# A change to a kernel

A Trainium2 kernel in raw Bass. Each change is traced through the code before it is run; then its result is given, and at the end why.

## The inputs

From the reference program:

~~~python
kernel_name = 'mk_seq_preln_d1_jaxref_r8_848b58'
~~~

The reference program's inputs, by name, type and shape:

~~~text
L0_attn_x: float32 [4, 512, 128]
L0_attn_Wq: float32 [128, 128]
L0_attn_bq: float32 [128]
L0_attn_Wk: float32 [128, 128]
L0_attn_bk: float32 [128]
L0_attn_Wv: float32 [128, 128]
L0_attn_bv: float32 [128]
L0_attn_Wp: float32 [128, 128]
L0_attn_bp: float32 [128]
L0_attn_Wo: float32 [128, 128]
L0_attn_bo: float32 [128]
L0_attn_u: float32 [1, 16, 1, 8]
L0_attn_v: float32 [1, 16, 1, 8]
L0_ffn_Wqkv: float32 [6, 128, 3072]
L0_ffn_q_scale: float32 [6, 64]
L0_ffn_k_scale: float32 [6, 64]
L0_ffn_Wo: float32 [6, 1024, 128]
L0_ffn_ln_g: float32 [6, 128]
L0_ffn_ln_b: float32 [6, 128]
L0_ffn_W1: float32 [6, 128, 682]
L0_ffn_b1: float32 [6, 682]
L0_ffn_W2: float32 [6, 341, 128]
L0_ffn_b2: float32 [6, 128]
~~~

## The kernel

This version passes the check below. Parts that the changes do not touch are left out, as marked.

~~~python
from contextlib import ExitStack
import concourse.bass as bass
from concourse import mybir
F32, BF16, I32 = mybir.dt.float32, mybir.dt.bfloat16, mybir.dt.int32
ALU, ACT, AX = mybir.AluOpType, mybir.ActivationFunctionType, mybir.AxisListType
P = 128
D = 128
BATCH, SEQ = 4, 512
SEQT = SEQ // P
TILES = BATCH * SEQT
EPS = 1e-5
H0, DP = 16, 8
# ... lines 13 to 15 left out
DEPTH, HEADS, DH, W = 6, 16, 64, 32
INNER = HEADS * DH
PAIRS = HEADS // 2
W2 = 2 * W
WT = P // W
DFF = int(D * 4 * 2 / 3)
FCH = 3
FW = -(-DFF // FCH)
QK_SCALE = 8.0
NORM_FLOOR = 1e-24
# ... lines 26 to 36 stand in the diff
        GROUPS = DEPTH * BATCH
        NT = SEQT * GROUPS
        wqkv = sb("wqkv", [P, 2, 3 * INNER])
        wo = sb("wo", [P, 2, PAIRS, D])
        w1 = sb("w1", [P, 2, 2 * FCH * FW])
        w2 = sb("w2", [FW, 2, FCH, D])
        b1 = sb("b1", [FW, 2, 2 * FCH])
# ... lines 44 to 55 stand in the diff
        roped = sb("roped", [P, 2, INNER])
        ss = sb("ss", [P, 2 * HEADS])
        rnorm = sb("rnorm", [P, 2 * HEADS])
        newton = sb("newton", [P, 2 * HEADS])
        power = sb("power", [P, SEQT])
        eps = sb("eps", [P, SEQT])
# ... lines 62 to 77 left out
        xnT = sb("xnT", [P, SEQ])
        gelu = sb("gelu", [FW, 2, SEQ])
        hT = sb("hT", [FW, FCH, SEQ])
# ... lines 81 to 87 stand in the diff
                 "o_turned oT_copied y_made y_added stats_made b2_added var_made var_eps rstd_made ropes_made "
# ... lines 89 to 95 stand in the diff
                 "KT": ("kT_copied",), "S": ("scores_taken",), "PT": ("p_copied",), "O": ("o_copied",), "OT": ("oT_copied",),
                 "H": ("gelu_made", "h_ready"), "XT": ("xT_copied",), "XN": ("xnT_copied",), "XS": ("xn_made",), "Y": ("y_added",),
                 "F": ("x_done",)}
        ONE = ("XT", "XN", "XS", "Y", "F")
        def room(kind, c=0):
            return ROOM[kind + str(c)] if kind == "H" else ROOM[kind]
# ... lines 102 to 107 stand in the diff
        def live(t):
            return 0 <= t < NT
        def lives(g):
            return 0 <= g < GROUPS
# ... lines 112 to 118 stand in the diff
        def _(sp):
# ... lines 120 to 128 stand in the diff
                for dst, src in loads:
                    sp.dma_start(dst, src).then_inc(s["weights"], 16)
            def windows(t):
                if live(t):
                    p = t % 2
                    sp.wait_ge(s["v_copied"], t + 1)
                    at_least(sp, s["o_summed"], t - 1)
                    for r in range(2):
                        sp.dma_start(vwin[W2 * r:W2 * r + W, p, 0, :], v[P - W:P, 1 - p, r, :]).then_inc(tail[p], 16)
                    for win in range(WT):
                        for r in range(2):
                            rows = v[W * win:W * win + W, p, r, :]
# ... lines 141 to 150 stand in the diff
                    load_layer(n // (SEQT * BATCH) + 1)
        @block.gpsimd
# ... lines 153 to 185 stand in the diff
                        scale = qkscale[:, layer % 2, n:n + 1, :].broadcast_to([P, SEQT * 2, DH])
                        nc.gpsimd.tensor_tensor(ropes[:, layer % 2, n, :, :], rope[:, n, :, :], scale,
                                                ALU.mult).then_inc(s["ropes_made"], 1)
            def add(n, t):
# ... lines 190 to 198 left out
            def norms(t):
                if live(t):
# ... lines 201 to 204 left out
                    done = t * (4 * NEWTON)
# ... lines 206 to 209 left out
                    for turn in range(NEWTON):
# ... lines 211 to 218 left out
                        last = turn == NEWTON - 1
                        nc.gpsimd.tensor_tensor(rnorm[:, :], rnorm[:, :], newton[:, :], ALU.mult
                                                ).then_inc(s["rnorm_made" if last else "newtoned"], 1)
            def scale(n, t):
                if live(t):
# ... lines 224 to 228 left out
                    nc.gpsimd.tensor_tensor(whole, whole, norm, ALU.mult).then_inc(s[name + "_roped"], 1)
            def deviations(g):
                if lives(g):
                    pool.wait_ge(s["var_made"], SEQT * (g + 1))
                    at_least(pool, s["xn_made"], g)
                    nc.gpsimd.tensor_tensor(rstd[:, :], meanvar[:, :, 1], eps[:, :], ALU.add).then_inc(s["var_eps"], 1)
                    pool.wait_ge(s["var_eps"], g + 1)
                    nc.gpsimd.tensor_tensor(rstd[:, :], rstd[:, :], power[:, :], ALU.pow).then_inc(s["rstd_made"], 1)
            def add_b2(g):
                if lives(g):
                    tiles = x[:, g % BATCH * SEQT:(g % BATCH + 1) * SEQT, :]
# ... lines 240 to 245 stand in the diff
                if step == 1:
                    deviations(g - 2)
                if step == 2:
                    add_b2(g - 2)
                add(0, n - 2)
                add(1, n - 2)
# ... lines 252 to 257 stand in the diff
        def _(act):
            def square(n, t):
                if live(t):
                    name = "qk"[n]
# ... lines 262 to 265 left out
            def copy_x(t):
                if live(t):
                    act.wait_ge(s["x_turned"], t + 1)
# ... lines 269 to 315 left out
            def copy_xn(g):
                if lives(g):
# ... lines 318 to 320 left out
                    nc.scalar.activation(xnT[:, :], bank("XN"), ACT.Identity, scale=of[:, 0:1],
                                         bias=of[:, 1:2]).then_inc(s["xnT_copied"], 1)
# ... lines 323 to 331 left out
            def gelus(g, c):
                if lives(g):
                    n = FCH * g + c
                    act.wait_ge(s["h_made"], n + 1)
# ... lines 336 to 341 stand in the diff
                copy_k(n - 2)
                if step == 0:
                    normalise(g - 2)
# ... lines 345 to 357 left out
        def _(pe):
            holder = {}
            def view(kind, c=0):
                return bank(kind) if kind in ONE else ring[:, room(kind, c), :, :]
            def take(kind, at, c=0):
# ... lines 363 to 365 left out
                    for name in FREED[held]:
                        pe.wait_ge(s[name], (before + 1) * (2 if held == "XT" else 1))
                holder[r] = (kind, FCH * at + c if kind == "H" else at)
# ... lines 369 to 376 stand in the diff
                if live(t):
                    pe.wait_ge(s["xT_copied"], 2 * (t + 1))
                    weights_in(pe, t)
                    out = take(kind, t)
                    at = "QKV".index(kind) * INNER
                    for half in range(2):
                        last = nc.tensor.matmul(out[:, half, :], xT[:, t % SEQT * P:(t % SEQT + 1) * P],
                                                wqkv[:, layer_of(t), at + half * 512:at + (half + 1) * 512], start=True, stop=True)
                    last.then_inc(s[kind.lower() + "_made"], 1)
            def turn_qk(n, t):
                if live(t):
# ... lines 388 to 390 left out
                    for j in range(PAIRS):
                        last = nc.tensor.transpose(out[:, j * P:(j + 1) * P], roped[:, n, j * P:(j + 1) * P], ident[:, :])
# ... lines 393 to 426 left out
            def attend(t, half):
                if live(t):
# ... lines 429 to 435 left out
                    for j in range(half * PAIRS // 2, (half + 1) * PAIRS // 2):
                        for win in range(WT):
                            for r in range(2):
                                rows = slice(r * DH, (r + 1) * DH)
                                last = nc.tensor.matmul(out[W * win:W * win + W, r, j * DH:(j + 1) * DH],
                                                        pT[rows, j, W * win:W * win + W],
                                                        vwin[rows, p, win, j * DH:(j + 1) * DH], start=True, stop=True)
                    if half == 1:
                        last.then_inc(s["o_summed"], 1)
            def turn_o(t):
                if live(t):
                    pe.wait_ge(s["o_copied"], t + 1)
                    out = take("OT", t).rearrange("p b c -> p (b c)")
                    for j in range(PAIRS):
                        last = nc.tensor.transpose(out[:, j * P:(j + 1) * P],
                                                   attended[:, j, :, :].rearrange("p r e -> p (r e)"), ident[:, :])
                    last.then_inc(s["o_turned"], 1)
# ... lines 453 to 458 stand in the diff
                                                stop=j == PAIRS - 1)
                    last.then_inc(s["y_made"], 1)
            def shift(g):
# ... lines 462 to 469 left out
            def turn_xn(g):
                if lives(g):
                    pe.wait_ge(s["xn_made"], g + 1)
                    out = take("XN", g)
                    for tile in range(SEQT):
                        last = nc.tensor.transpose(out[:, tile * P:(tile + 1) * P], xn[:, tile, :], ident[:, :])
                    last.then_inc(s["xn_turned"], 1)
            def hidden(g, c):
                if lives(g):
                    pe.wait_ge(s["xnT_copied"], g + 1)
                    out = take("H", g, c)
                    for half, part in enumerate((FCH + c, c)):
                        last = nc.tensor.matmul(out[0:FW, half, :], w1[:, layer_of(SEQT * g), part * FW:(part + 1) * FW],
                                                xnT[:, :], start=True, stop=True)
                    last.then_inc(s["h_made"], 1)
            def project_ffn(g):
                if lives(g):
                    pe.wait_ge(s["h_ready"], FCH * (g + 1))
                    out = take("F", g)
                    for tile in range(SEQT):
                        for c in range(FCH):
# ... lines 491 to 498 stand in the diff
                if step == 3:
                    shift(g - 1)
                project("K", n)
# ... lines 502 to 522 left out
        def _(dve):
# ... lines 524 to 606 left out
            def add_ffn(g):
                if lives(g):
                    tiles = x[:, g % BATCH * SEQT:(g % BATCH + 1) * SEQT, :]
                    dve.wait_ge(s["f_made"], g + 1)
# ... lines 611 to 617 stand in the diff
                take_max(n - 2)
                take_scores(n - 2)
# ... lines 620 to 633 left out
                    gate(g - 2, 2)
                if step == 2:
# ... lines 636 to 642 stand in the diff
        meanvar = ctx.enter_context(nc.sbuf_tensor(name + "_meanvar", [P, TILES, 2], F32))
        rstd = ctx.enter_context(nc.sbuf_tensor(name + "_rstd", [P, TILES], F32))
        power = ctx.enter_context(nc.sbuf_tensor(name + "_power", [P, TILES], F32))
        stats_made, var_made, var_eps, power_made, rstd_made, normed = (
            ctx.enter_context(nc.semaphore(f"{name}_{n}"))
            for n in ("stats_made", "var_made", "var_eps", "power_made", "rstd_made", "normed"))
        with nc.Block() as block:
            @block.vector
            def _(dve):
                for t in range(TILES):
                    nc.vector.bn_stats(stats[:, t, :], src[:, t, :]).then_inc(stats_made, 1)
                dve.wait_ge(stats_made, TILES)
                for t in range(TILES):
                    nc.vector.bn_aggr(meanvar[:, t, :], stats[:, t, :]).then_inc(var_made, 1)
                dve.wait_ge(var_made, TILES)
                nc.vector.tensor_scalar(rstd[:, :], meanvar[:, :, 1], EPS, None, ALU.add).then_inc(var_eps, 1)
                dve.wait_ge(rstd_made, 1)
                for t in range(TILES):
                    nc.vector.tensor_scalar(dst[:, t, :], src[:, t, :], meanvar[:, t, 0:1], rstd[:, t:t + 1],
                                            ALU.subtract, ALU.mult).then_inc(normed, 1)
                dve.wait_ge(normed, TILES)
            @block.gpsimd
            def _(pool):
                nc.gpsimd.memset(power[:, :], -0.5).then_inc(power_made, 1)
# ... lines 667 to 673 stand in the diff
        def sem(name):
            return ctx.enter_context(nc.semaphore("a_" + name))
# ... lines 676 to 687 stand in the diff
        posm = sb("posm", [P, VARS, S])
        with ExitStack() as first:
            def sb1(name, shape):
                return first.enter_context(nc.sbuf_tensor(name, shape, F32))
            def sem1(name):
                return first.enter_context(nc.semaphore("p_" + name))
            xnT = sb1("xnT_a", [P, TILES * P])
# ... lines 695 to 712 stand in the diff
                    def project(n, b, bank, signal):
                        nc.tensor.matmul(ps[:, bank, :], wproj[:, n, :], xnT[:, b * S:(b + 1) * S],
                                         start=True, stop=True).then_inc(signal, 1)
                    pe.wait_ge(s["loaded"], LOADS)
                    nc.tensor.transpose(ps[:, 4, 0:D], wpT[:, :], ident[:, :]).then_inc(s["wp_turned"], 1)
                    for t in range(TILES):
                        nc.tensor.transpose(ps[:, t // 4, (t % 4) * P:(t % 4 + 1) * P], attn[:, t, :],
                                            ident[:, :]).then_inc(s["turned"], 1)
                    pe.wait_ge(s["wp_copied"], 1)
                    nc.tensor.matmul(ps[:, 5, :], wp[:, :], table[:, :], start=True, stop=True).then_inc(s["pos_made"], 1)
                    for b in range(BATCH):
                        pe.wait_ge(s["copied"], b + 1)
                        at_least(pe, s["q_read"], 2 * (b - 1))
                        project(0, b, 6 + b % 2, s["q_made"])
                        if b == 1:
                            pe.wait_ge(s["pos_read"], VARS)
                        at_least(pe, s["k_read"], VARS * (b - 1))
                        project(1, b, 4 + b % 2, s["k_made"])
                    for t in range(TILES):
                        nc.tensor.matmul(ps[:, t // 4, (t % 4) * D:(t % 4 + 1) * D], xnT[:, t * P:(t + 1) * P],
                                         wproj[:, 2, :], start=True, stop=True).then_inc(s["v_made"], 1)
                @block.scalar
                def _(act):
                    for b in range(BATCH):
                        act.wait_ge(s["turned"], 4 * (b + 1))
                        nc.scalar.copy(xnT[:, b * S:(b + 1) * S], ps[:, b, :]).then_inc(s["copied"], 1)
                    act.wait_ge(s["biases"], 3)
                    act.wait_ge(s["pos_made"], 1)
                    for a in range(VARS):
                        nc.scalar.activation(posm[:, a, :], ps[:, 5, :], ACT.Identity, scale=extra[:, a:a + 1],
                                             bias=extra[:, 4 + a:5 + a]).then_inc(s["pos_read"], 1)
                    for b in range(BATCH):
                        act.wait_ge(s["q_made"], b + 1)
                        for dst, bias in ((qvT, 9), (quT, 8)):
                            nc.scalar.activation(dst[:, b * S:(b + 1) * S].rearrange("c (i p) -> c i p", p=P),
                                                 ps[:, 6 + b % 2, :].rearrange("c (p i) -> c i p", i=STEPS), ACT.Identity,
                                                 bias=extra[:, bias:bias + 1]).then_inc(s["q_read"], 1)
                @block.vector
                def _(dve):
                    dve.wait_ge(s["loaded"], LOADS)
                    nc.vector.tensor_reduce(extra[:, 0:VARS], ident[:, :].rearrange("p (g a d) -> p a g d", a=VARS, d=DP), AX.XY,
                                            ALU.add).then_inc(s["mask_made"], 1)
                    nc.vector.tensor_tensor(extra[:, 8:9], cols[:, 0:1], cols[:, 2:3], ALU.add).then_inc(s["biases"], 1)
                    nc.vector.tensor_tensor(extra[:, 9:10], cols[:, 0:1], cols[:, 3:4], ALU.add).then_inc(s["biases"], 1)
                    dve.wait_ge(s["mask_made"], 1)
                    nc.vector.tensor_tensor(extra[:, 4:8], extra[:, 0:4], cols[:, 4:5].broadcast_to([P, VARS]),
                                            ALU.mult).then_inc(s["biases"], 1)
                    dve.wait_ge(s["wp_turned"], 1)
                    nc.vector.tensor_copy(wp[:, :], ps[:, 4, 0:D]).then_inc(s["wp_copied"], 1)
                    for b in range(BATCH):
                        dve.wait_ge(s["k_made"], b + 1)
                        for a in range(VARS):
                            nc.vector.tensor_scalar(kTm[:, a, b * S:(b + 1) * S], ps[:, 4 + b % 2, :], cols[:, 1:2],
                                                    extra[:, a:a + 1], ALU.add, ALU.mult).then_inc(s["k_read"], 1)
                    dve.wait_ge(s["cleared"], 1)
                    for b in range(BATCH):
                        dve.wait_ge(s["v_made"], 4 * (b + 1))
                        for t in range(4 * b, 4 * b + 4):
# ... lines 771 to 777 stand in the diff
                    nc.gpsimd.memset(vaug[:, :, :, :], 0.0).then_inc(s["filled"], 1)
                    pool.wait_ge(s["filled"], 1)
                    nc.gpsimd.memset(vaug[:, :, :, DP:DP + 1], 1.0).then_inc(s["cleared"], 1)
        with ExitStack() as second:
            def sb2(name, shape):
                return second.enter_context(nc.sbuf_tensor(name, shape, F32))
# ... lines 784 to 796 left out
            ps = second.enter_context(nc.psum_tensor("ps_b", [P, 8, 512], F32))
            names = ("zeroed blank w_made w_copied c_made c_taken scaled p_turned p_ready o_summed o_copied o_turned inv_made "
                     "o_done").split()
            s = {n: sem(n) for n in names}
            written = [sem(f"written{n}") for n in range(NW)]
            read = [sem(f"read{n}") for n in range(NR)]
            flat = scratch.rearrange("n s c -> n (s c)")
            def of(r):
                return r // (2 * STEPS), r % STEPS, r // STEPS % 2 * 2
            def place(pair):
                return FIRST_KEPT + pair % KEPT * 2
            def in_slot(slots, n):
                return 16 * (n // len(slots) + 1)
# ... lines 810 to 815 stand in the diff
                        if n // 2 >= KEPT:
                            for done in range((n // 2 - KEPT) * 2, (n // 2 - KEPT) * 2 + 2):
                                sp.wait_ge(read[done % NR], in_slot(read, done))
                        rows_of = scratch[place(n // 2):place(n // 2) + 2, :, :].rearrange("h (p i) c -> p h i c", i=STEPS)
                        sp.dma_start(rows_of[:, :, i:i + 2, :].rearrange("p h i c -> p h (i c)"),
                                     wrows[:, n % NW, :, :, :].rearrange("p h i c -> p h (i c)")).then_inc(written[n % NW], 16)
                @block.tensor
                def _(pe):
# ... lines 824 to 874 left out
                def _(dve):
                    nc.vector.memset(wrows[:, :, :, :, 0:1], 0.0).then_inc(s["zeroed"], 1)
                    nc.vector.memset(ps[:, 6, :], 0.0).then_inc(s["blank"], 1)
                    for c in range(ROUNDS + 6):
# ... lines 879 to 888 left out
                        if c % 2 and 0 < m <= UNITS * STEPS and m % STEPS == 0:
# ... lines 890 to 893 left out
                            nc.vector.reciprocal(inv[:, :, :, :], o[:, :, :, :, DP]).then_inc(s["inv_made"], 1)
                            dve.wait_ge(s["inv_made"], n + 1)
                            heads = attn[:, b * STEPS:(b + 1) * STEPS, :].rearrange("p t (g a d) -> p t g a d", a=VARS, d=DP)
                            for f in range(2):
                                ins = nc.vector.tensor_tensor(heads[:, :, 2 * f:2 * f + 2, a, :], o[:, f, :, :, 0:DP],
                                                              inv[:, f, :, :].unsqueeze(3).broadcast_to([P, STEPS, 2, DP]),
                                                              ALU.mult)
                            ins.then_inc(s["o_done"], 1)
# ... lines 902 to 907 stand in the diff
                            nc.gpsimd.tensor_scalar(less[:, c % 2, k, :], less[:, c % 2, k, :], -1.0, lowest[:, c % 2, k:k + 1],
                                                    ALU.mult, ALU.add).then_inc(s["scaled"], 1)
                @block.scalar
                def _(act):
                    act.wait_ge(s["zeroed"], 1)
                    for r in range(ROUNDS + LAG + 6):
# ... lines 914 to 921 left out
                        if r % 2 == 0 and 0 <= n < ROUNDS // 2:
# ... lines 923 to 926 left out
                            src = flat[place(n // 2):place(n // 2) + 2, S:(S + 1) * S].rearrange("h (p i t) -> p h i t", i=STEPS, t=S)
                            act.dma_start(shifted[:, n % NR, :, :, :].rearrange("p h i t -> p h (i t)"),
                                          src[:, :, i:i + 2, :].rearrange("p h i t -> p h (i t)")).then_inc(read[n % NR], 16)
                        t = c - 1
                        if 0 <= t < ROUNDS:
                            at_least(act, s["o_summed"], t // 2 - 1)
                            for k in range(2):
                                act.wait_ge(s["p_turned"], 2 * t + k + 1)
                                nc.scalar.activation(pT[:, t // 2 % 2, t % 2 * 2 + k, :], ps[:, 4 + k, :], ACT.Exp
                                                     ).then_inc(s["p_ready"], 1)
                        m = (c - 3) // 2
                        if c % 2 and 0 <= m < UNITS * STEPS and m % STEPS == STEPS - 1:
                            n = m // STEPS
# ... lines 940 to 991 stand in the diff
                nc.vector.tensor_tensor(x[:, :, :], x[:, :, :], x1[:, :, :], ALU.add).then_inc(added, 1)
            @block.sync
            def _(sp):
                sp.wait_ge(added, 1)
                sp.dma_start(out.rearrange("b s d -> (b s) d").rearrange(tiled, p=P), x[:, :, :]).then_inc(stored, 16)
                sp.wait_ge(stored, 16)
def attention_layout(a):
# ... lines 999 to 1002 left out
    fcols = [np.concatenate([np.sin((col + off) * freq[:, None]), np.cos((col + off) * freq[:, None])]) for off in (SEQ, 0)]
    i, j = np.arange(P)[:, None], np.arange(P + 1)[None, :]
    wp = a["Wp"].reshape(D, H0, DP).transpose(1, 2, 0)
    cols = np.zeros((P, 8), np.float32)
# ... lines 1007 to 1021 left out
    w1 = np.zeros((DEPTH, D, 2, FCH * FW), np.float32)
    w1[:, :, :, :DFF] = f["W1"].reshape(DEPTH, D, 2, DFF)
    b1 = np.zeros((DEPTH, 2, FCH * FW), np.float32)
    b1[:, :, :DFF] = f["b1"].reshape(DEPTH, 2, DFF)
    w2 = np.zeros((DEPTH, FCH * FW, D), np.float32)
# ... lines 1027 to 1030 left out
    base = (half + 0.4 * DH) / (1.4 * DH)
    scale = np.concatenate([base[None, :] ** ((t - SEQ // 2) / (W // 2))[:, None]] * 2, -1)
    sign = np.where(np.arange(DH) < DH // 2, 1.0, -1.0)
    rope = np.empty((P, 2, SEQT * 2, DH), np.float32)
    for n, sc in enumerate((scale, 1.0 / scale)):
        for part, table in enumerate((np.cos(freqs) * sc, np.sin(freqs) * sc * sign)):
# ... lines 1037 to 1062 left out
    x_in = declare("in_x", np.asarray(inputs["L0_attn_x"]))
# ... lines 1064 to 1069 left out
~~~

## The check

Each version is built for the chip and then run in the instruction-level simulator with its race detector on. The run must end, and the outputs must be finite and agree with the reference within bounds. A version can fail by a data race, a semaphore race, a deadlock, NaN or inf, wrong values, a read of memory that it has not written, or a refusal by the build. The simulator fills memory that was never written with NaN and refuses most reads of bytes that still belong to an earlier tile.

## Change 1, to the kernel above

~~~diff
--- before.py
+++ after.py
@@ -26,11 +26,11 @@
 MASKED = -1e30
 FIRST_BITS = float(0x5f3759df)
 NEWTON = 3
-READY = 4 + 2 * 2 * WT + 5
+TABLES = 2 + 2 * 2 * WT + 5
 def at_least(eng, sem, count):
     if count > 0:
         eng.wait_ge(sem, count)
-def local_layers(nc, x, w):
+def local_layers(nc, x_in, x1, x, w, kept):
     with ExitStack() as ctx:
         def sb(name, shape, dt=F32):
             return ctx.enter_context(nc.sbuf_tensor(name, shape, dt))
@@ -44,12 +44,11 @@
         ln = sb("ln", [P, 2, 2])
         b2 = sb("b2", [P, 2, D])
         qkscale = sb("qkscale", [P, 2, 2, DH])
-        rope = sb("rope", [P, 2, SEQT * 2, DH])
         ropes = sb("ropes", [P, 2, 2, SEQT * 2, DH])
-        ident = sb("ident_l", [P, P])
-        identb = sb("identb", [P, P], BF16)
-        bias = sb("bias", [P, 2, PAIRS, W2], BF16)
-        down = sb("down", [P, 2, P])
+        ident, identb, bias, down, rope = (kept[n] for n in ("ident", "identb", "bias", "down", "rope"))
+        first_stats = sb("first_stats", [P, TILES, 6])
+        first_meanvar = sb("first_meanvar", [P, TILES, 2])
+        first_rstd = sb("first_rstd", [P, TILES])
         xT = sb("xT", [P, SEQ + 1])
         squares = sb("squares", [P, 2, INNER])
         turned = sb("turned", [P, 2, 2, INNER])
@@ -81,7 +80,8 @@
         ring = ctx.enter_context(nc.psum_tensor("ring", [P, 3, 2, 512], F32))
         tpose = ctx.enter_context(nc.psum_tensor("tpose", [P, 512], F32))
         yps = ctx.enter_context(nc.psum_tensor("yps", [P, 512], F32))
-        names = ("cleared loaded ready weights placed0 placed1 tail0 tail1 x_turned xT_copied "
+        names = ("x1_loaded x1_biased a_turned a_copied a_projected a_added n_stats n_var n_eps n_rstd normed qkv_in "
+                 "cleared ready weights placed0 placed1 tail0 tail1 x_turned xT_copied "
                  "q_made q_squared q_rotated q_added q_summed q_roped q_turned qT_copied "
                  "k_made k_squared k_rotated k_added k_summed k_roped k_turned kT_copied clamped newtoned rnorm_made "
                  "v_made v_copied scored maxed scores_taken exped p_turned p_copied p_summed rinv_made o_summed o_copied "
@@ -89,7 +89,7 @@
                  "offset_made xn_made xn_turned xnT_copied shifted h_made gelu_made h_ready f_made x_done").split()
         s = {n: ctx.enter_context(nc.semaphore("l_" + n)) for n in names}
         placed, tail = (s["placed0"], s["placed1"]), (s["tail0"], s["tail1"])
-        PLACED, TAIL, LOADS = 14 * 16, 2 * 16, 11 * 16
+        PLACED, TAIL, LOADS = 14 * 16, 2 * 16, 9 * 16
         CLEARED = 3
         ROOM = {"XS": 4, "K": 0, "V": 1, "PT": 2, "Y": 3, "H0": 2, "H1": 1, "H2": 0, "O": 2, "QT": 1, "KT": 0, "Q": 1, "S": 2, "XN": 4, "OT": 0, "XT": 3, "F": 4}
         FREED = {"Q": ("q_squared",), "K": ("k_squared",), "V": ("v_copied",), "QT": ("qT_copied",),
@@ -102,6 +102,12 @@
         def bank(kind):
             r = room(kind)
             return ring[:, r, 0, :] if r < 3 else (tpose, yps)[r - 3][:, :]
+        def turned_bank(b):
+            return ring[:, b // 2, b % 2, :]
+        def projected_bank(b):
+            return (ring[:, 2, 0, :], ring[:, 2, 1, :], tpose[:, :], yps[:, :])[b]
+        def attended_T(b):
+            return squares[:, b // 2, b % 2 * SEQ:(b % 2 + 1) * SEQ]
         def halves_of(g, tile):
             half = D // 2
             return x[:, g % BATCH * SEQT + tile, 0:half], bank("XS")[:, tile * half:(tile + 1) * half]
@@ -112,7 +118,7 @@
         def layer_of(t):
             return t // (SEQT * BATCH) % 2
         def weights_in(eng, t):
-            eng.wait_ge(s["weights"], LOADS * (t // (SEQT * BATCH) + 1))
+            eng.wait_ge(s["qkv_in"], 2 * 16 * (t // (SEQT * BATCH) + 1))
         PERIODS = range(-3, NT + 14)
         block = ctx.enter_context(nc.Block())
         @block.sync
@@ -120,9 +126,10 @@
             def load_layer(layer):
                 p = layer % 2
                 at_least(sp, s["x_done"], BATCH * (layer - 1))
-                loads = [(wqkv[:, p, :], w["wqkv"][layer]), (w1[:, p, :], w["w1"][layer]), (w2[:, p, :, :], w["w2"][layer]),
-                         (b1[:, p, :], w["b1"][layer]), (ln[:, p, :], w["ln"][layer]), (b2[:, p, :], w["b2"][layer]),
-                         (qkscale[:, p, :, :], w["qk"][layer])]
+                for dst, src in ((qkscale[:, p, :, :], w["qk"][layer]), (wqkv[:, p, :], w["wqkv"][layer])):
+                    sp.dma_start(dst, src).then_inc(s["qkv_in"], 16)
+                loads = [(w1[:, p, :], w["w1"][layer]), (w2[:, p, :, :], w["w2"][layer]),
+                         (b1[:, p, :], w["b1"][layer]), (ln[:, p, :], w["ln"][layer]), (b2[:, p, :], w["b2"][layer])]
                 for a in range(2):
                     for r in range(2):
                         loads.append((wo[r * DH:(r + 1) * DH, p, a::2, :], w["wo"][layer][a * DH:(a + 1) * DH, r::2, :]))
@@ -141,10 +148,9 @@
                             sp.dma_start(vwin[W2 * r + W:W2 * r + W2, p, win, :], rows).then_inc(placed[p], 16)
                             if win + 1 < WT:
                                 sp.dma_start(vwin[W2 * r:W2 * r + W, p, win + 1, :], rows).then_inc(placed[p], 16)
-            for dst, src in ((rope[:, :, :, :], w["rope"]), (ident[:, :], w["ident"])):
-                sp.dma_start(dst, src).then_inc(s["loaded"], 16)
+            sp.dma_start(x1[:, :, :], x_in).then_inc(s["x1_loaded"], 16)
+            load_layer(0)
             sp.wait_ge(s["cleared"], CLEARED)
-            load_layer(0)
             for n in range(NT):
                 windows(n)
                 if n % (SEQT * BATCH) == 10 and n // (SEQT * BATCH) + 1 < DEPTH:
@@ -153,33 +159,25 @@
         def _(pool):
             nc.gpsimd.memset(v[:, 1, :, :], 0.0).then_inc(s["cleared"], 1)
             nc.gpsimd.memset(kT[:, :, 0:W], 0.0).then_inc(s["cleared"], 1)
-            nc.gpsimd.memset(down[:, :, :], 0.0).then_inc(s["ready"], 1)
             nc.gpsimd.memset(power[:, :], -0.5).then_inc(s["ready"], 1)
             nc.gpsimd.memset(eps[:, :], EPS).then_inc(s["ready"], 1)
-            nc.gpsimd.memset(bias[:, :, :, :], 0.0).then_inc(s["ready"], 1)
-            ready = 4
-            for first in range(2):
-                for win in range(WT):
-                    view = bias[W * win:W * win + W, first, :, :]
-                    pool.wait_ge(s["ready"], ready)
-                    nc.gpsimd.affine_select(out=view, in_=view, compare_op=ALU.is_ge, fill=MASKED, base=0,
-                                            pattern=[[0, PAIRS], [1, W2]], channel_multiplier=-1).then_inc(s["ready"], 1)
-                    pool.wait_ge(s["ready"], ready + 1)
-                    nc.gpsimd.affine_select(out=view, in_=view, compare_op=ALU.is_ge, fill=MASKED, base=W,
-                                            pattern=[[0, PAIRS], [-1, W2]], channel_multiplier=1).then_inc(s["ready"], 1)
-                    ready += 2
-            pool.wait_ge(s["ready"], ready)
-            for r in range(2):
-                nc.gpsimd.memset(bias[DH * r:DH * r + W, 1, :, 0:W], MASKED).then_inc(s["ready"], 1)
-                pool.wait_ge(s["ready"], ready + r + 1)
-            pool.wait_ge(s["loaded"], 32)
-            nc.gpsimd.tensor_copy(identb[:, :], ident[:, :]).then_inc(s["ready"], 1)
-            nc.gpsimd.tensor_copy(down[:, 0, 1:P], ident[:, 0:P - 1]).then_inc(s["ready"], 1)
-            nc.gpsimd.tensor_copy(down[:, 1, 0:1], ident[:, P - 1:P]).then_inc(s["ready"], 1)
-            pool.wait_ge(s["ready"], READY)
+            pool.wait_ge(s["x1_loaded"], 16)
+            for b in range(BATCH):
+                tiles = x1[:, b * SEQT:(b + 1) * SEQT, :]
+                nc.gpsimd.tensor_tensor(tiles, tiles, kept["bo"][:, :].unsqueeze(1).broadcast_to([P, SEQT, D]), ALU.add
+                                        ).then_inc(s["x1_biased"], 1)
+            pool.wait_ge(s["ready"], 2)
+            def first_deviations(b):
+                of_batch = first_rstd[:, b * SEQT:(b + 1) * SEQT]
+                pool.wait_ge(s["n_var"], SEQT * (b + 1))
+                nc.gpsimd.tensor_tensor(of_batch, first_meanvar[:, b * SEQT:(b + 1) * SEQT, 1], eps[:, :], ALU.add
+                                        ).then_inc(s["n_eps"], 1)
+                pool.wait_ge(s["n_eps"], b + 1)
+                nc.gpsimd.tensor_tensor(of_batch, of_batch, power[:, :], ALU.pow).then_inc(s["n_rstd"], 1)
             def make_ropes(layer):
                 if layer < DEPTH:
                     weights_in(pool, SEQT * BATCH * layer)
+                    pool.wait_ge(kept["loaded"], 16)
                     at_least(pool, s["k_rotated"], SEQT * BATCH * (layer - 1))
                     at_least(pool, s["q_rotated"], SEQT * BATCH * (layer - 1))
                     for n in range(2):
@@ -240,6 +238,7 @@
                     pool.wait_ge(s["xn_made"], g + 1)
                     nc.gpsimd.tensor_tensor(tiles, tiles, b2[:, layer_of(SEQT * g), :].unsqueeze(1).broadcast_to([P, SEQT, D]),
                                             ALU.add).then_inc(s["b2_added"], 1)
+            first_deviations(0)
             make_ropes(0)
             for n in PERIODS:
                 step, g = n % SEQT, n // SEQT
@@ -252,6 +251,8 @@
                 norms(n - 2)
                 scale(0, n - 2)
                 scale(1, n - 2)
+                if n in (1, 3, 5):
+                    first_deviations(n // 2 + 1)
                 if n >= 0 and n % (SEQT * BATCH) == 13:
                     make_ropes(n // (SEQT * BATCH) + 1)
         @block.scalar
@@ -336,6 +337,10 @@
                     at_least(act, s["h_ready"], n - 1)
                     nc.scalar.activation(gelu[:, n % 2, :], ring[0:FW, room("H", c), 0, :], ACT.Gelu,
                                          bias=b1[:, layer_of(SEQT * g), FCH + c:FCH + c + 1]).then_inc(s["gelu_made"], 1)
+            for b in range(BATCH):
+                act.wait_ge(s["a_turned"], b + 1)
+                nc.scalar.copy(attended_T(b).rearrange("c (p i) -> c i p", i=SEQT),
+                               turned_bank(b).rearrange("c (i p) -> c i p", p=P)).then_inc(s["a_copied"], 1)
             for n in PERIODS:
                 step, g = n % SEQT, n // SEQT
                 copy_q(n - 2)
@@ -369,8 +374,10 @@
                 return view(kind, c)
             def turn_x(t):
                 if live(t):
-                    if t % SEQT == 0:
-                        at_least(pe, s["x_done"], t // SEQT - BATCH + 1)
+                    if t < TILES:
+                        pe.wait_ge(s["normed"], t + 1)
+                    elif t % SEQT == 0:
+                        pe.wait_ge(s["x_done"], t // SEQT - BATCH + 1)
                     out = take("XT", t)
                     nc.tensor.transpose(out[:, 0:P], x[:, t % TILES, :], ident[:, :]).then_inc(s["x_turned"], 1)
             def project(kind, t):
@@ -453,6 +460,7 @@
             def project_out(t):
                 if live(t):
                     pe.wait_ge(s["oT_copied"], t + 1)
+                    pe.wait_ge(s["weights"], LOADS * (t // (SEQT * BATCH) + 1))
                     out = take("Y", t)
                     for j in range(PAIRS):
                         last = nc.tensor.matmul(out[:, 0:D], oT[:, j, :], wo[:, layer_of(t), j, :], start=j == 0,
@@ -491,8 +499,26 @@
                             last = nc.tensor.matmul(out[:, tile * D:(tile + 1) * D], hT[:, c, tile * P:(tile + 1) * P],
                                                     w2[:, layer_of(SEQT * g), c, :], start=c == 0, stop=c == FCH - 1)
                     last.then_inc(s["f_made"], 1)
-            pe.wait_ge(s["loaded"], 32)
-            pe.wait_ge(s["ready"], READY)
+            def turn_attended(b):
+                for i in range(SEQT):
+                    last = nc.tensor.transpose(turned_bank(b)[:, i * P:(i + 1) * P], x[:, b * SEQT + i, :], ident[:, :])
+                last.then_inc(s["a_turned"], 1)
+            def project_attended(b):
+                pe.wait_ge(s["a_copied"], b + 1)
+                for i in range(SEQT):
+                    last = nc.tensor.matmul(projected_bank(b)[:, i * D:(i + 1) * D], attended_T(b)[:, i * P:(i + 1) * P],
+                                            kept["wo"][:, :], start=True, stop=True)
+                last.then_inc(s["a_projected"], 1)
+            turn_attended(0)
+            turn_attended(1)
+            project_attended(0)
+            turn_attended(2)
+            project_attended(1)
+            turn_attended(3)
+            project_attended(2)
+            project_attended(3)
+            pe.wait_ge(s["a_added"], BATCH)
+            pe.wait_ge(kept["made"], TABLES)
             pe.wait_ge(s["cleared"], CLEARED)
             for n in PERIODS:
                 step, g = n % SEQT, n // SEQT
@@ -611,7 +637,29 @@
                     dve.wait_ge(s["b2_added"], g + 1)
                     nc.vector.tensor_tensor(tiles, bank("F").rearrange("p (t d) -> p t d", d=D), tiles,
                                             ALU.add).then_inc(s["x_done"], 1)
+            def add_attended(b):
+                dve.wait_ge(s["a_projected"], b + 1)
+                dve.wait_ge(s["x1_biased"], b + 1)
+                tiles = x1[:, b * SEQT:(b + 1) * SEQT, :].rearrange("p t d -> p (t d)")
+                nc.vector.tensor_tensor(tiles, projected_bank(b), tiles, ALU.add).then_inc(s["a_added"], 1)
+            def first_statistics(b):
+                dve.wait_ge(s["a_added"], b + 1)
+                for t in range(b * SEQT, (b + 1) * SEQT):
+                    nc.vector.bn_stats(first_stats[:, t, :], x1[:, t, :]).then_inc(s["n_stats"], 1)
+                dve.wait_ge(s["n_stats"], SEQT * (b + 1))
+                for t in range(b * SEQT, (b + 1) * SEQT):
+                    nc.vector.bn_aggr(first_meanvar[:, t, :], first_stats[:, t, :]).then_inc(s["n_var"], 1)
+            def first_norm(b):
+                dve.wait_ge(s["n_rstd"], b + 1)
+                for t in range(b * SEQT, (b + 1) * SEQT):
+                    nc.vector.tensor_scalar(x[:, t, :], x1[:, t, :], first_meanvar[:, t, 0:1], first_rstd[:, t:t + 1],
+                                            ALU.subtract, ALU.mult).then_inc(s["normed"], 1)
             nc.vector.memset(xT[D // 2:D, 0:1], 0.0).then_inc(s["cleared"], 1)
+            add_attended(0)
+            first_statistics(0)
+            for b in range(1, BATCH):
+                add_attended(b)
+            first_norm(0)
             for n in PERIODS:
                 step, g = n % SEQT, n // SEQT
                 rotate(0, n)
@@ -636,7 +684,32 @@
                     add_ffn(g - 3)
                 take_attended(n - 2)
                 sum_squares(1, n)
+                if n in (0, 2, 4):
+                    first_statistics(n // 2 + 1)
+                if n in (1, 3, 5):
+                    first_norm(n // 2 + 1)
             dve.wait_ge(s["x_done"], GROUPS)
+def layer_tables(nc, pool, ident, identb, bias, down, made):
+    nc.gpsimd.memset(down[:, :, :], 0.0).then_inc(made, 1)
+    nc.gpsimd.memset(bias[:, :, :, :], 0.0).then_inc(made, 1)
+    done = 2
+    for first in range(2):
+        for win in range(WT):
+            view = bias[W * win:W * win + W, first, :, :]
+            pool.wait_ge(made, done)
+            nc.gpsimd.affine_select(out=view, in_=view, compare_op=ALU.is_ge, fill=MASKED, base=0,
+                                    pattern=[[0, PAIRS], [1, W2]], channel_multiplier=-1).then_inc(made, 1)
+            pool.wait_ge(made, done + 1)
+            nc.gpsimd.affine_select(out=view, in_=view, compare_op=ALU.is_ge, fill=MASKED, base=W,
+                                    pattern=[[0, PAIRS], [-1, W2]], channel_multiplier=1).then_inc(made, 1)
+            done += 2
+    pool.wait_ge(made, done)
+    for r in range(2):
+        nc.gpsimd.memset(bias[DH * r:DH * r + W, 1, :, 0:W], MASKED).then_inc(made, 1)
+        pool.wait_ge(made, done + r + 1)
+    nc.gpsimd.tensor_copy(identb[:, :], ident[:, :]).then_inc(made, 1)
+    nc.gpsimd.tensor_copy(down[:, 0, 1:P], ident[:, 0:P - 1]).then_inc(made, 1)
+    nc.gpsimd.tensor_copy(down[:, 1, 0:1], ident[:, P - 1:P]).then_inc(made, 1)
 def layer_norm_tiles(nc, src, dst, name):
     with ExitStack() as ctx:
         stats = ctx.enter_context(nc.sbuf_tensor(name + "_stats", [P, TILES, 6], F32))
@@ -667,7 +740,7 @@
                 pool.wait_ge(power_made, 1)
                 pool.wait_ge(var_eps, 1)
                 nc.gpsimd.tensor_tensor(rstd[:, :], rstd[:, :], power[:, :], ALU.pow).then_inc(rstd_made, 1)
-def relative_attention(nc, x, w, scratch):
+def relative_attention(nc, x_in, attn, w, scratch, kept, rope):
     with ExitStack() as ctx:
         def sb(name, shape, dt=F32):
             return ctx.enter_context(nc.sbuf_tensor(name, shape, dt))
@@ -676,12 +749,11 @@
         S = SEQ
         STEPS = S // P
         VP, VA = 32, DP + 1
-        ident = sb("ident_a", [P, P])
-        wproj = sb("wproj", [P, 4, D])
+        ident = kept["ident"]
+        wproj = sb("wproj", [P, 3, D])
         cols = sb("cols", [P, 8])
         extra = sb("extra", [P, 12])
-        rows = sb("rows", [P, 2, D])
-        attn = sb("attn", [P, TILES, D])
+        bv = sb("bv", [P, D])
         vaug = sb("vaug", [P, TILES, H0, VA])
         qvT, quT = sb("qvT", [P, TILES * P]), sb("quT", [P, TILES * P])
         kTm = sb("kTm", [P, VARS, TILES * P])
@@ -695,18 +767,26 @@
             table = sb1("table", [P, S])
             wpT = sb1("wpT", [P, D])
             wp = sb1("wp", [P, D])
+            x = sb1("x0", [P, TILES, D])
+            x_loaded = sem1("x_loaded")
+            with nc.Block() as block:
+                @block.sync
+                def _(sp):
+                    sp.dma_start(x[:, :, :], x_in).then_inc(x_loaded, 16)
+                    sp.wait_ge(x_loaded, 16)
             layer_norm_tiles(nc, x, attn, "norm1")
             ps = first.enter_context(nc.psum_tensor("ps_a", [P, 8, 512], F32))
             names = ("loaded turned copied mask_made biases wp_turned wp_copied pos_made pos_read q_made k_made v_made q_read "
                      "k_read v_read cleared filled").split()
             s = {n: sem1(n) for n in names}
-            LOADS = 6 * 16
+            LOADS = 8 * 16
             with nc.Block() as block:
                 @block.sync
                 def _(sp):
                     for dst, src in ((ident[:, :], w["ident"]), (wpT[:, :], w["wpT"][:, :, 0, :].rearrange("h p d -> (h p) d")),
-                                     (table[:, :], w["fcols"][:, 1, 0:S]), (wproj[:, :, :], w["wproj"]),
-                                     (cols[:, :], w["cols"]), (rows[:, :, :], w["rows"])):
+                                     (table[:, :], w["fcols"][:, 1, 0:S]), (wproj[:, :, :], w["wproj"][:, 0:3, :]),
+                                     (kept["wo"][:, :], w["wproj"][:, 3, :]), (cols[:, :], w["cols"]),
+                                     (bv[:, :], w["rows"][:, 0, :]), (kept["bo"][:, :], w["rows"][:, 1, :])):
                         sp.dma_start(dst, src).then_inc(s["loaded"], 16)
                 @block.tensor
                 def _(pe):
@@ -771,7 +851,7 @@
                             nc.vector.tensor_tensor(
                                 vaug[:, t, :, 0:DP],
                                 ps[:, b, (t % 4) * D:(t % 4 + 1) * D].rearrange("p (h d) -> p h d", d=DP),
-                                rows[:, 0, :].rearrange("p (h d) -> p h d", d=DP), ALU.add).then_inc(s["v_read"], 1)
+                                bv[:, :].rearrange("p (h d) -> p h d", d=DP), ALU.add).then_inc(s["v_read"], 1)
                     dve.wait_ge(s["v_read"], TILES)
                 @block.gpsimd
                 def _(pool):
@@ -810,6 +890,7 @@
             with nc.Block() as block:
                 @block.sync
                 def _(sp):
+                    sp.dma_start(kept["rope"][:, :, :, :], rope).then_inc(kept["loaded"], 16)
                     for n in range(ROUNDS // 2):
                         u, i, g = of(2 * n)
                         sp.wait_ge(s["w_copied"], 4 * n + 4)
@@ -902,6 +983,7 @@
                     dve.wait_ge(s["o_done"], UNITS)
                 @block.gpsimd
                 def _(pool):
+                    layer_tables(nc, pool, ident, kept["identb"], kept["bias"], kept["down"], kept["made"])
                     for c in range(ROUNDS):
                         for k in range(2):
                             pool.wait_ge(s["c_taken"], 2 * c + k + 1)
@@ -940,52 +1022,23 @@
                             act.wait_ge(s["o_summed"], m + 1)
                             at_least(act, s["o_turned"], n)
                             nc.scalar.copy(oT[:, :], ps[:, 6, :]).then_inc(s["o_copied"], 1)
-        with ExitStack() as third:
-            aT = third.enter_context(nc.sbuf_tensor("aT", [P, TILES, P], F32))
-            ps = third.enter_context(nc.psum_tensor("ps_c", [P, 8, 512], F32))
-            turned, copied, projected, added = (sem("c_" + n) for n in ("turned", "copied", "projected", "added"))
-            with nc.Block() as block:
-                @block.tensor
-                def _(pe):
-                    for t in range(TILES):
-                        nc.tensor.transpose(ps[:, t // 4, (t % 4) * P:(t % 4 + 1) * P], attn[:, t, :],
-                                            ident[:, :]).then_inc(turned, 1)
-                    for t in range(TILES):
-                        pe.wait_ge(copied, t // 4 + 1)
-                        nc.tensor.matmul(ps[:, 4 + t // 4, (t % 4) * D:(t % 4 + 1) * D], aT[:, t, :], wproj[:, 3, :],
-                                         start=True, stop=True).then_inc(projected, 1)
-                @block.scalar
-                def _(act):
-                    for b in range(BATCH):
-                        act.wait_ge(turned, 4 * (b + 1))
-                        nc.scalar.copy(aT[:, 4 * b:4 * b + 4, :].rearrange("c t q -> c (t q)").rearrange("c (p i) -> c i p", i=STEPS),
-                                       ps[:, b, :].rearrange("c (i p) -> c i p", p=P)).then_inc(copied, 1)
-                @block.vector
-                def _(dve):
-                    tiles = x[:, :, :]
-                    nc.vector.tensor_tensor(tiles, tiles, rows[:, 1:2, :].broadcast_to([P, TILES, D]),
-                                            ALU.add).then_inc(added, 1)
-                    dve.wait_ge(added, 1)
-                    for b in range(BATCH):
-                        dve.wait_ge(projected, 4 * (b + 1))
-                        tiles = x[:, 4 * b:4 * b + 4, :].rearrange("p t d -> p (t d)")
-                        nc.vector.tensor_tensor(tiles, ps[:, 4 + b, :], tiles, ALU.add).then_inc(added, 1)
-                    dve.wait_ge(added, 1 + BATCH)
 def whole_kernel(nc, x_in, out, attention, layers):
     with ExitStack() as ctx:
-        x1 = ctx.enter_context(nc.sbuf_tensor("x1", [P, TILES, D], F32))
-        x_loaded, added, stored = (ctx.enter_context(nc.semaphore(n)) for n in ("x_loaded", "x_added", "out_stored"))
+        def sb(name, shape, dt=F32):
+            return ctx.enter_context(nc.sbuf_tensor(name, shape, dt))
+        added, stored = (ctx.enter_context(nc.semaphore(n)) for n in ("x_added", "out_stored"))
         scratch = nc.dram_tensor("scratch_w", [BATCH * H0, SEQ, SEQ + 1], F32).ap()
         tiled = "(t p) d -> p t d"
-        with nc.Block() as block:
-            @block.sync
-            def _(sp):
-                sp.dma_start(x1[:, :, :], x_in.rearrange("b s d -> (b s) d").rearrange(tiled, p=P)).then_inc(x_loaded, 16)
-                sp.wait_ge(x_loaded, 16)
-        relative_attention(nc, x1, attention, scratch)
-        x = ctx.enter_context(nc.sbuf_tensor("x", [P, TILES, D], F32))
-        layer_norm_tiles(nc, x1, x, "norm2")
-        local_layers(nc, x, layers)
+        x_tiles = x_in.rearrange("b s d -> (b s) d").rearrange(tiled, p=P)
+        x = sb("x", [P, TILES, D])
+        kept = {"ident": sb("ident", [P, P]), "identb": sb("identb", [P, P], BF16), "down": sb("down", [P, 2, P]),
+                "bias": sb("bias", [P, 2, PAIRS, W2], BF16), "rope": sb("rope", [P, 2, SEQT * 2, DH]),
+                "wo": sb("wo_a", [P, D]), "bo": sb("bo", [P, D])}
+        for n in ("made", "loaded"):
+            kept[n] = ctx.enter_context(nc.semaphore("kept_" + n))
+        relative_attention(nc, x_tiles, x, attention, scratch, kept, layers["rope"])
+        x1 = sb("x1", [P, TILES, D])
+        local_layers(nc, x_tiles, x1, x, layers, kept)
         with nc.Block() as block:
             @block.vector
             def _(dve):
~~~

### Trace

1. Hunks in order.
 - `READY` becomes `TABLES`, and `local_layers` takes `x_in, x1, kept`.
 - `rope, ident, identb, bias, down` come from `kept`; `first_stats/meanvar/rstd` are new.
 - The semaphore names change, and weight `LOADS` goes from 11 to 9 DMAs.
 - `turned_bank`, `projected_bank` and `attended_T` (in `squares`) are new.
 - `weights_in` now waits on `qkv_in`.
 - SP loads x1 and layer 0 before its wait on `cleared`.
 - Pool drops the table building, adds `bo` to x1 and gains `first_deviations`.
 - ACT copies the turned attention. PE gets a prologue, new waits in `turn_x` and a `weights` wait in `project_out`.
 - DVE gains `add_attended`, `first_statistics` and `first_norm`.
 - `layer_tables` moves to the second attention block.
 - The attention output goes into x, its loads become 8, and the third stage goes.

2. Counts.
 - Tables: 2 memsets, then 2*4*2 = 16 selects, 2 memsets and 3 copies give 23. `TABLES = 2 + 16 + 5` = 23.
 - Weights: w1, w2, b1, ln and b2 are 5, plus 2*2 pieces of wo makes 9, which is 9*16.
 - `qkv_in`: 2 DMAs per layer against `2 * 16 * (layer + 1)`.
 - Attention loads: ident, wpT, table, wproj, wo, cols, bv and bo are 8.
 - `ready`: two memsets against 2. `cleared`: two on Pool and one on DVE against 3. All agree.

3. Are the tables ordered on Pool? The first select waits for `made` 2 and its partner for 3. The last pair leaves 18, which is waited for before the MASKED memsets. Each MASKED memset is followed by a wait (19, 20), so `down`'s memset is complete before its two disjoint copies. `ident` was loaded in the previous block, where PE and DVE wait for all 8 loads. PE waits for 23 before the layer loop. Rope is filled by a DMA on `kept["loaded"]`, and `make_ropes` waits for 16 before reading it.

4. Is x intact across its roles? norm1 writes it, the PE transposes read it, then the second block writes the heads and waits for all `o_done`. The new prologue transposes x into ring banks. `first_norm(0)` overwrites x tiles 0..3 only after `add_attended(3)` waited for `a_projected` 4. PE reaches that count after `turn_attended(3)`, and the Trainium skill's TensorE page says matmuls complete in program order. No transpose is still reading x.

5. Prologue banks. The turned banks are ring 0/0, 0/1, 1/0 and 1/1; the projected ones are ring 2/0, 2/1, tpose and yps. These are eight distinct banks. ACT waits for `a_turned` b+1 before reading, and DVE for `a_projected` b+1. PE never rewrites any of them before `a_added` 4. Since each `a_added` needs that batch's projection, which needs `a_copied`, ACT has read all four turned banks too. No two engines meet in one bank.

6. `attended_T(b)` occupies `squares[b//2, b%2*512...]`: b=3 gives row 1, columns 512..1023, which fits. The later squares follow `q_made` or `k_made`, issued after the prologue matmuls on PE, so those reads are over. The copy's permutation is the removed one: destination column p*4+i takes source i*128+p, and block i then multiplies the same wo.

7. x1. SP loads it, Pool waits for 16, and each batch gets bo and increments `x1_biased`. DVE waits b+1 and adds one PSUM operand and one SBUF operand of [P,512], which is legal. `bn_stats` waits for `a_added` b+1 and `bn_aggr` for `n_stats` 4(b+1). Pool waits for `n_var` 4(b+1), then its own `n_eps` b+1 before the pow. `first_norm` waits for `n_rstd` b+1, which carries meanvar as well. `eps` and `power` are covered by `ready` 2. For b=3 the slices are 12..15 with counts 16 and 4.

8. Can the interleaving deadlock? Before the loop, DVE gives batch 0's statistics, Pool runs `first_deviations(0)`, and DVE finishes `first_norm(0)`. Then DVE statistics for 1, 2, 3 come at n=0, 2, 4 and norms at n=1, 3, 5; Pool's deviations come at n=1, 3, 5. At Pool n=5 the earlier work is `scale(.,3)`. DVE in period 5 has already passed `take_attended(3)`, which depends on those scales, so `first_norm(3)` waits for nothing later. At n=1 Pool's t=-1 work is dead, and it needs only DVE's statistics from n=0.

9. Does PE need a norm too soon? `turn_x(4)` waits for `normed` 5, issued at the end of DVE period 1. The lookahead with which PE calls `turn_x` is in omitted lines. A lookahead of one or two puts the call in PE period 3 or 2, after DVE period 1. A lookahead of three would put it in period 1, and its place in that period would matter. `PERIODS` starting at -3 leaves this open, a residual risk. Batches 2 and 3 have more slack.

10. Waits after t=16. The `elif` asks for `x_done` t//4-3: t=16 gives 1 and t=92 gives 20, the same counts as before. Below 16 the old `at_least` was empty, and `normed` now covers it.

11. Can weights be read early? `wo` is guarded in `project_out`. w1, w2, b1, ln and b2 serve work after `y_added`, hence after `project_out`, as far as the printed users go. Some users of `ln` are left out. Can layer 1's DMAs satisfy layer 0's count? They are issued after `windows(10)`, which waits for `v_copied` 11 and `o_summed` 9. Under the pipeline's order PE is then past its first waits on both counts. Layer 0's DMAs no longer follow `cleared`, but the three cleared regions are v, kT and xT, none of which they write.

12. Space. During attention the fixed tensors total 8192+8960+2048 = 19200 bytes against 19968 before; x0 adds 8192 only in the small first stage. The layers grow by 576 bytes of statistics and 1024 of wo_a and bo. The total cannot be formed, but the growth is small.

13. Weighing: the riskiest new access is `first_norm` overwriting x, closed by `dve.wait_ge(s["a_projected"], b + 1)` up to b=3. The riskiest wait is `normed` in `turn_x`, whose call distance is unseen. No printed line yields a fault, so the forecast is a pass, with a hang as the main alternative.

Verdict before the run: it passes the check (chance of passing: 82 in 100).

### Result

The version passed the check. It also gave the right result on a Trainium2 chip.

## Why change 1 passed

A near version deadlocked:

~~~text
DeadlockException: Deadlock detected!
simulate(): machine quiescent with 19 timeline(s) still parked — deadlock:
  Core 0: PL waits for DVE, DVE waits for PL.
  Core 0: PL is stuck at I-8974 (TensorTensor, kernel.py:173): l_n_var (Sem159) is 8 and must be >= 12. DVE I-38213 (BNStatsAggregate, kernel.py:651) would add 1, but comes 19 instructions after I-38183, where DVE is stuck; 7 more instructions would add to it.
  Core 0: DVE is stuck at I-38183 (TensorTensor, kernel.py:560): l_q_added (Sem176) is 2 and must be >= 4. PL I-8979 (TensorTensor, kernel.py:195) 
~~~

From that version to this one:

~~~diff
--- before.py
+++ after.py
@@ -243,6 +243,4 @@
             for n in PERIODS:
                 step, g = n % SEQT, n // SEQT
-                if n in (1, 3, 5):
-                    first_deviations(n // 2 + 1)
                 if step == 1:
                     deviations(g - 2)
@@ -254,4 +252,6 @@
                 scale(0, n - 2)
                 scale(1, n - 2)
+                if n in (1, 3, 5):
+                    first_deviations(n // 2 + 1)
                 if n >= 0 and n % (SEQT * BATCH) == 13:
                     make_ropes(n // (SEQT * BATCH) + 1)
~~~

The easiest place to break was the circle between Pool and DVE over the late batch statistics. DVE calls `first_statistics(n // 2 + 1)` at the end of periods 0, 2 and 4. Before that, in period 2, it needs Pool's `q_added` at 4. Pool adds for t = n - 2, so t = 1 is added in Pool's period 3, by `add(0, n - 2)`.

In the near version `first_deviations(2)` stood at the head of Pool's period 3. It waits for `n_var` 4*3 = 12, but batches 0 and 1 give only 8. The message shows this: `l_n_var` is 8 and must be >= 12, while DVE is stuck with `l_q_added` at 2, needing 4. The `BNStatsAggregate` that would help comes 19 instructions later on DVE. The Pool instruction cut off in the message, I-8979, is likely the add that DVE needs.

This version places `if n in (1, 3, 5):` after both adds, `norms` and both `scale` calls. Pool therefore serves t = 1 before it waits, DVE reaches its statistics, and `n_var` reaches 12. In period 5, t = 3 is served before the wait for 16. The rule comes from the code and the message: each engine's program waits in its written order.

The trace in hindsight. The forecast was right. Step 8 decided it, since it placed Pool's t = 3 work before `first_deviations(3)`. It left the main link untested: `n_var` 12 and 16 come from DVE periods 2 and 4, and DVE's period 2 needs Pool's adds for t = 1, made in Pool's period 3. It ran n = 1 and n = 5 but skipped n = 3, where the near version stopped.

Step 9 rested on left-out lines for the distance at which `turn_x` is called, and steps 11 and 12 on unseen users and an unformed total. The passing run settles the doubt about a hang in step 9 and the space doubt in step 12.

To carry over. When prologue work is spread into a software-pipelined loop on two engines, run each inserted wait against its place within the period, and check that whatever the other engine needs to reach the awaited increment is issued before that wait.
